# A change to a kernel

A Trainium2 kernel in raw Bass. Each change is traced through the code before it is run; then its result is given, and at the end why.

## The inputs

The reference program's inputs, by name, type and shape:

~~~text
x: float32 [64, 64, 1024]
cond_128: float32 [64, 128]
fside_S_0: float32 [64]
L0_cond_W0: float32 [128, 128]
L0_cond_b0: float32 [128]
L0_cond_W1: float32 [128, 128]
L0_cond_b1: float32 [128]
L0_cond_W2: float32 [128, 8]
L0_cond_b2: float32 [8]
L0_cond_weight: float32 [8, 64, 64, 1]
L0_cond_bias_k: float32 [8, 64]
L0_ffn_weight: float32 [1024, 1024]
L0_ffn_bias: float32 [1024]
L1_cond_weight: float32 [64, 16, 9]
L1_cond_c_weight: float32 [64, 128]
L1_ffn_W_q: int32 [1024, 1024]
L1_ffn_scale: float16 [1024, 8]
L1_ffn_zero: float16 [1024, 8]
L1_ffn_bias: float16 [1024]
~~~

## The kernel

This version passes the check below. Parts that the changes do not touch are left out, as marked.

~~~python
import concourse.bass as bass
from concourse import mybir
from contextlib import ExitStack
def adaln_ffn_kernel(nc, x, cond, fside, cw0, cb0, cw1, cb1, cw2, cb2, cwk, cbk,
                     f0w, f0b, convw, ctxw, f1q, f1s, f1z, f1b, out):
    fp32, bf16, fp16 = mybir.dt.float32, mybir.dt.bfloat16, mybir.dt.float16
    i32, i16 = mybir.dt.int32, mybir.dt.int16
    ALU, ACT, AX = mybir.AluOpType, mybir.ActivationFunctionType, mybir.AxisListType
    B, C, L = x.shape
    P = 128
    T = B * C // P
    NB = P // C
    K = cwk.shape[0]
    D = cond.shape[1]
    CG, TAPS = convw.shape[1], convw.shape[2]
    G = C // CG
    R8 = P // CG
    S = L // R8
    PAD = TAPS // 2
    KT = L // P
    NG = f1s.shape[1]
    H = 512
    Q4 = H // 2
    BG = NB * G
    SW = S + 2
# ... lines 26 to 28 left out
    x_t = x.rearrange("(t b) c l -> t (b c) l", b=NB)
    out_t = out.rearrange("(t b) c l -> t (b c) l", b=NB)
    ctx = ExitStack()
    with ctx:
        def sb(name, shape, dt):
            return ctx.enter_context(nc.sbuf_tensor(name, shape, dt))
        def sem(name):
            return ctx.enter_context(nc.semaphore(name))
        split_d = nc.dram_tensor("split_rows", (2, P, R8 * SW * 2), fp16, kind="Internal").ap()
        Y = sb("Y", [P, T * L], fp32)
        f0T = sb("f0T", [P, KT, L], bf16)
        f1T = sb("f1T", [P, KT, L], fp16)
        work = sb("work", [P, 9232], fp32)
# ... lines 42 to 46 left out
        stat = sb("stat", [P, 48], fp32)
        def slot(n, k=1):
            return Y[:, n * L:(n + k) * L]
        def slot_dyn(t):
            return Y[:, bass.ds(t * L, L)]
        def mix_src(h, par, b):
            rows = pair[h][par * C:(par + 1) * C, :]
            return rows.rearrange("p (m c t b) -> p b t c m", m=2, c=KC // 2, t=T)[:, b]
        def mix_dst(h, par, b):
            rows = mixw[b * C:(b + 1) * C, :, b * C:(b + 1) * C]
            return rows.rearrange("p t (h c m o) -> p h o t c m", h=2, c=KC // 2, m=2)[:, h, par]
        def held(eng, value):
            return value if isinstance(value, int) else eng.snap(value)
        def w0c(r):
            return fixed[:, (r % 2) * H:(r % 2 + 1) * H].bitcast(bf16)
        def w1i(n):
            return (slot(16 + n) if n < 5 else work[:, (n * L):(n + 1) * L]).bitcast(i32)
        def w1c(n):
            at = (8 * L, 7 * L, W0_SLOT, W0_SLOT, W0_SLOT + 1, 8 * L, 5 * L, 6 * L)[n]
            words = slot(at)[:, n % 2 * H:(n % 2 + 1) * H] if 2 <= n < 5 else work[:, at:at + H]
            return words.bitcast(fp16)
        mixw = work[:, 0:T * P].rearrange("p (t m) -> p t m", t=T)
        KC = P // K
        KF = C * C // KC
        KR = K * KC
        wkf = work[0:KR, 5 * L:5 * L + KF]
        attM = work[0:KR, 6 * L:6 * L + KC * B].rearrange("p (c b) -> p c b", c=KC)
        idle_rows = f1T[:, 0, 0:H]
        wide_taps = f0T[:, 0, 0:CG * R8 * 4].bitcast(fp32).rearrange("p (c j) -> p c j", c=CG)
        tapsf = slot(21)
        taps_rows = slot(22).rearrange("p (w c r) -> p w c r", w=R8, c=CG)
        mlp = slot(23)
        W0_SLOT = 24
        w0f = slot(W0_SLOT, 8).rearrange("p (r l) -> p r l", r=R8)
        wz = [work[:, 4096 + n * H:4096 + (n + 1) * H].bitcast(bf16) for n in range(2)]
        mw0, mw1 = mlp[:, 0:128], mlp[:, 128:256]
        emb, ctw = mlp[0:B, 256:384], mlp[:, 384:512]
# ... lines 84 to 107 left out
        o += BG * SW
        y1s = [work[:, o + n * L:o + (n + 1) * L].bitcast(fp16).rearrange("p (e k m) -> p e k m", e=2, k=KT)
               for n in range(2)]
        NS = 3 * TAPS
        NC = NS + 2
        shifted = work[0:NC, o:o + L]
        b1_row = work[0:1, o + L:o + L + H].bitcast(fp16)
        b1_wide = fixed[0:1, :]
        assert o + 2 * L <= 8704
        ctxcol = consts[:, 0:T]
        window = consts[:, 32:32 + 2 * R8]
        windowp = consts[:, 48:72].bitcast(fp16).rearrange("p (u e) -> p e u", e=3)
        windowc = consts[:, 48:72].bitcast(fp16)
        tapcols = consts[:, 84:84 + 2 * NC]
        tapsum, tapsum2 = tapcols[:, 0:NS:3], tapcols[:, 1:NS:3]
        combT = work[0:NC, 8704:8704 + 2 * P]
        aggcol = consts[:, 144:144 + T]
        groups = [(0, 1), (1, 1), (2, 2)] + [g for r in range(1, R8) for g in ((3 * r + 1, 2), (3 * r + 3, 1))]
        groups += [(25, 2), (27, 2), (29, 1), (30, 1), (31, 1)]
        groups[-1:] = [(31, 0), (31, 1)]
        NGRP = len(groups)
        amax_t = stat[:, 0:NGRP]
        part_max, w_part = stat[:, 40:41], stat[:, 33:34]
        w_rows = stat[:, 20:20 + R8]
        x_inv, w_inv = stat[:, 36:37], stat[:, 37:38]
        x_mul, w_mul = stat[:, 38:39], stat[:, 39:40]
        acc_neg = stat[:, 42:43]
        x_wide = consts[:, 80:81]
        nmax, rsum, rinv = stat[0:B, 43:44], stat[0:B, 44:45], stat[0:B, 45:46]
        gelu_probe = stat[:, 41:42]
        w_all, x_all = stat[0:1, 46:47], stat[0:1, 47:48]
        ones = work[0:1, 8960:8960 + P]
        ident_b = small[:, 0:P].bitcast(bf16)
        ident_h = small[:, P:2 * P]
        pair = [ctx.enter_context(nc.psum_tensor(f"pair{n}", [P, 2 * H], fp32)) for n in range(4)]
        ps = [pair[n // 2][:, (n % 2) * H:(n % 2 + 1) * H] for n in range(8)]
        def turned_taps(q):
            return tapsf[:, q * H:(q + 1) * H].rearrange("p (r f a) -> p f r a", r=R8 // 2, a=CG)
        def taps_part(e, q):
            return taps16[:, e, :, :, 4 * q:4 * q + 4].rearrange("p h g r a -> p (h g) r a")
        ld = {n: sem("ld_" + n) for n in ("emb", "mw0", "mw1", "mw2", "ctw", "mbk", "wk", "fcol", "zs", "b0", "b1",
                                          "convw", "window")}
        ld_w0 = [sem(f"ld_w0_{n}") for n in range(R8)]
        ld_f1 = [sem(f"ld_f1_{n}") for n in range(KT)]
        ld_x = [sem(f"ld_x{n}") for n in range(T)]
# ... lines 153 to 156 left out
        window_zero = sem("window_zero")
# ... lines 158 to 171 left out
        mix_mm = sem("mix_mm")
        placed_act = sem("placed_act")
# ... lines 174 to 176 left out
        w1_less = sem("w1_less")
# ... lines 178 to 189 left out
        w0q = sem("w0q")
# ... lines 191 to 219 left out
        lo_done = sem("lo_done")
        moved_sp = [sem(f"moved_sp{b}") for b in range(NB)]
        moved_pool = [sem(f"moved_pool{b}") for b in range(NB)]
        split_out = sem("split_out")
        split_in = sem("split_in")
        conv_done = sem("conv_done")
        yhi_done = sem("yhi_done")
        ylo_done = sem("ylo_done")
        seeded = sem("seeded")
        f1_done = sem("f1_done")
        res_done = sem("res_done")
        stored = sem("stored")
        turns0 = {3 * r + 7: r for r in range(R8)}
        turns1 = {3 * n + 8: n for n in range(KT - 2)}
        turn_order = []
        for t in range(T):
            if t in turns0:
                turn_order.append(("w0", turns0[t]))
            if t in turns1:
                turn_order.append(("w1", turns1[t]))
        turn_order += [("w1", KT - 2), ("w1", KT - 1)]
        def turn_at(kind, n):
            return turn_order.index((kind, n))
        def split_row(g):
            return split[g * CG:(g + 1) * CG].rearrange("p r s e -> p (r s e)")
        def conv_row(g):
            return convin[:, g].rearrange("p s e -> p (s e)")
        block = ctx.enter_context(nc.Block())
        @block.sync
        def _(sp):
            row = lambda a: a.rearrange("(a n) -> a n", a=1)
            f0_rows = f0w.rearrange("(r s) l -> s r l", r=R8)
            def load_mixing(t):
                sp.dma_start(slot(t), x_t[t]).then_inc(ld_x[t], 16)
            def load_w0(r):
                sp.dma_start(w0f[:, r, :], f0_rows[:, r, :]).then_inc(ld_w0[r], 16)
            def load_w1(n):
                sp.dma_start(w1i(n), f1q[n * P:(n + 1) * P, :]).then_inc(ld_f1[n], 16)
# ... lines 258 to 274 left out
            for n in range(7):
# ... lines 276 to 278 left out
                if n == 5:
                    sp.wait_ge(mix_mm, 2)
                    sp.wait_ge(mlp_mm, 6)
                load_w1(n)
# ... lines 283 to 286 left out
            load_mixing(15)
            sp.wait_ge(taps_split, 4)
            load_mixing(21)
            load_mixing(22)
            for t in range(16, 21):
                sp.wait_ge(w1_less, t - 15)
                load_mixing(t)
            sp.wait_ge(wT_mm, turn_at("w1", 1) + 1)
            load_w1(7)
            sp.wait_ge(ctx_done, 2)
            sp.wait_ge(agg_done, 2)
            load_mixing(23)
            for r in range(R8):
                sp.wait_ge(w0q, r + 1)
                if r < 2:
                    sp.wait_ge(wT_mm, turn_at("w1", 3 + r) + 1)
                load_mixing(W0_SLOT + r)
            def load_x(t, n):
                sp.dma_start(slot_dyn(t), x_t[t]).then_inc(ld_x2[n], 16)
            def store(t):
                sp.wait_ge(res_done, 2 * t + 2)
                sp.wait_ge(x_step, 4)
                sp.dma_start(out_t[t], slot_dyn(t)).then_inc(stored, 16)
            def turn_q(t, n):
                sp.wait_ge(q_done, t - 2)
                sp.wait_ge(x_step, 4)
                load_x(t, n)
                sp.dma_start_transpose(out=qT[n], in_=qn[n]).then_inc(qT_in[n], 16)
            def turn(t, n, conv_read):
                both, back = held(sp, 2 * t + 2), held(sp, 16 * t - 16)
                if conv_read is not None:
                    conv_read = held(sp, conv_read)
                sp.wait_ge(lo_done, both)
                sp.dma_start(split_d[n], split.rearrange("p r s e -> p (r s e)")).then_inc(split_out, 16)
                sp.wait_ge(split_out, back)
                if conv_read is not None:
                    sp.wait_ge(conv_done, conv_read)
                sp.dma_start(convin.rearrange("p g s e -> p g (s e)"),
                             split_d[n].rearrange("(g c) (r f) -> (c r) g f", g=BG, r=R8)).then_inc(split_in, 16)
            for t in range(2):
                sp.wait_ge(first_q, 2 * t + 2)
                load_x(t, t % 2)
            def move(t):
                sp.wait_ge(lo_done, 2 * t + 2)
                for b in range(NB):
                    if t:
                        sp.wait_ge(conv_done, b + 1)
                    for g in (b * G, b * G + 1):
                        sp.dma_start(conv_row(g), split_row(g)).then_inc(moved_sp[b], 16)
            move(0)
            sp.wait_ge(first_q, 6)
            sp.wait_ge(moved_sp[1], 32)
            load_x(2, 0)
            move(1)
            sp.wait_ge(f0_done, 4)
            turn_q(3, 1)
            turn(2, 0, 4)
            sp.wait_ge(f0_done, 6)
            turn_q(4, 0)
            def phase2(t, n, more):
                store(t - 3)
                turn(t, n, 2 * t)
                if more:
                    turn_q(t + 2, n)
            with sp.Fori(3, T - 2 - 1, 2) as i:
                for n in range(2):
                    phase2(i + n, 1 - n, True)
            phase2(T - 3, 1, True)
            for n in range(2):
                phase2(T - 2 + n, n, False)
            store(T - 3)
            store(T - 2)
            for n, c in enumerate((slice(0, H), slice(H, H + Q4), slice(H + Q4, L))):
                sp.wait_ge(res_done, 2 * T - 1 + n)
                sp.dma_start(out_t[T - 1, :, c], slot(T - 1)[:, c]).then_inc(stored, 16)
            sp.wait_ge(stored, 16 * (T + 2))
        @block.gpsimd
        def _(pool):
# ... lines 365 to 377 left out
            nc.gpsimd.memset(tapcols[:, NC + 2:NC + 3], 1.0).then_inc(tapcols_made, 1)
            nc.gpsimd.memset(window, 0.0).then_inc(window_zero, 1)
            nc.gpsimd.memset(windowp[:, 2], 1.0).then_inc(windowp_ones, 1)
            pool.wait_ge(ld["convw"], 32)
# ... lines 382 to 390 left out
            for r in range(R8):
                o = (r + 4) % R8
                ev = nc.gpsimd.tensor_copy(taps_rows[:, :, :, r], wide_taps[:, :, o:o + R8].rearrange("p c w -> p w c"))
            ev.then_inc(taps_made, 1)
            grp = lambda a: a.rearrange("p (g k) -> p g k", g=NG)
            wide = lambda a: a.unsqueeze(2).to_broadcast([P, NG, L // NG])
            def times_w1(n):
                pool.wait_ge(zs_ev, 1)
                pool.wait_ge(w1_less, n + 1)
                nc.gpsimd.tensor_tensor(grp(w1c(n)), grp(w1c(n)), wide(scale_of(n)), ALU.mult).then_inc(w1d, 1)
            def round_w0(r):
                if r >= 2:
                    pool.wait_ge(wT_mm, turn_at("w0", r - 2) + 1)
                pool.wait_ge(w_chain, 3 * r + 3)
                nc.gpsimd.tensor_tensor(w0c(r), w0f[:, r, :], wz[r % 2], ALU.subtract).then_inc(w0q, 1)
            for q in range(2):
                pool.wait_ge(taps_ev, 1)
                nc.gpsimd.tensor_copy(taps_part(0, q), turned_taps(q)).then_inc(taps_split, 1)
            for q in range(2):
                pool.wait_ge(taps_split, q + 1)
                nc.gpsimd.tensor_tensor(taps_part(1, q), turned_taps(q), taps_part(0, q), ALU.subtract)\
                    .then_inc(taps_split, 1)
            win_src = f0b.rearrange("(s r) -> s r", r=R8)
            for r in range(R8):
                round_w0(r)
                times_w1(r)
                if r == 0:
                    pool.wait_ge(window_zero, 1)
                    pool.dma_start(window[:, PAD:PAD + R8], win_src).then_inc(ld["window"], 16)
                    pool.dma_start(window[1:P, 0:PAD], win_src[0:P - 1, R8 - PAD:R8]).then_inc(ld["window"], 16)
                    pool.dma_start(window[0:P - 1, PAD + R8:], win_src[1:P, 0:PAD]).then_inc(ld["window"], 16)
            pool.wait_ge(ld["window"], 48)
            nc.gpsimd.tensor_copy(windowp[:, 0], window).then_inc(window_parts, 1)
            pool.wait_ge(window_parts, 1)
            nc.gpsimd.tensor_tensor(windowp[:, 1], window, windowp[:, 0], ALU.subtract).then_inc(window_parts, 1)
            row = lambda a: a.rearrange("(a n) -> a n", a=1)
            pool.wait_ge(w1_less, KT)
            pool.dma_start(b1_row, row(f1b)).then_inc(ld["b1"], 16)
            pool.wait_ge(w0q, R8)
            pool.wait_ge(wT_mm, turn_at("w0", R8 - 1) + 1)
            pool.wait_ge(ld["b1"], 16)
            nc.gpsimd.tensor_copy(b1_wide, b1_row).then_inc(b1_cast, 1)
            pool.wait_ge(wT_mm, 2 * KT)
# ... lines 434 to 447 left out
        def _(act):
# ... lines 449 to 455 left out
            act.wait_ge(mlp_mm, 1)
            nc.scalar.copy(embT, ps[0][:, 0:B]).then_inc(mlp_ev, 1)
            act.wait_ge(mlp_mm, 2)
            nc.scalar.activation(h0T, ps[1][:, 0:B], ACT.Gelu).then_inc(mlp_ev, 1)
            act.wait_ge(mlp_mm, 3)
            nc.scalar.activation(h1T, ps[2][:, 0:B], ACT.Gelu).then_inc(mlp_ev, 1)
            act.wait_ge(mlp_ev, 4)
            nc.scalar.activation(ex, ps[3][0:B, 0:K], ACT.Exp, bias=nmax, accum_out=rsum).then_inc(mlp_ev, 1)
            nc.scalar.copy(ident_b, ident[:, :]).then_inc(ident_cast, 1)
            nc.scalar.copy(ident_h, ident[:, :]).then_inc(ident_cast, 1)
            act.wait_ge(mixw_zero, 4)
            for m in range(2):
                act.wait_ge(mix_mm, m + 1)
                for par in range(2 - m):
                    for b in range(NB):
                        ev = nc.scalar.copy(mix_dst(m, par, b), mix_src(m, par, b))
                ev.then_inc(placed_act, 1)
            cols = lambda a, r: a[r, 0:B].rearrange("p (t b) -> p b t", b=NB)
            act.wait_ge(mlp_mm, 6)
            for b in range(NB):
                r = slice(b * C, (b + 1) * C)
                nc.scalar.copy(aggcol[r, :], ps[6][r, 320:384].rearrange("p (t b) -> p b t", b=NB)[:, b])\
                    .then_inc(agg_done, 1)
            def keep_mixed(t):
                for h in range(2 if t == T - 1 else 1):
                    c = slice(h * H, (h + 1) * H) if t == T - 1 else slice(0, L)
                    act.wait_ge(mixed, t + 1 + h)
                    nc.scalar.activation(slot(t)[:, c], pair[t % 2][:, c], ACT.Identity, bias=aggcol[:, t:t + 1])\
                        .then_inc(mixed_ev, 1)
            def keep_turned(dst, dt, at):
                act.wait_ge(wT_mm, at + 1)
                pb = ps[4 + at % 2][:, :].bitcast(dt).rearrange("p (k q) -> p k q", k=KT)
                nc.scalar.copy(dst, pb).then_inc(wT_ev, 1)
            def keep_w0(r):
                keep_turned(f0T[:, :, r * P:(r + 1) * P], bf16, turn_at("w0", r))
            def keep_w1(n):
                keep_turned(f1T[:, :, n * P:(n + 1) * P], fp16, turn_at("w1", n))
            def scale_w0(r):
                if r >= 2:
                    act.wait_ge(w0q, r - 1)
                nc.scalar.activation(wz[r % 2], w0f[:, r, :], ACT.Copy, scale=w_mul).then_inc(w0v, 1)
            def scaled(t, n=None):
                if n is None:
                    act.wait_ge(first_q, 6)
                else:
                    act.wait_ge(q_done, t - 3)
                nc.scalar.activation(expo[1 if n is None else n], slot_dyn(t), ACT.Copy, scale=x_wide).then_inc(wide_done, 1)
                nc.scalar.activation(slot_dyn(t), slot_dyn(t), ACT.Copy, scale=x_mul).then_inc(v_done, 1)
            def first_scaled(t):
                for h in range(2):
                    c = slice(h * H, (h + 1) * H)
                    act.wait_ge(x_step, 2)
                    if t == 0:
                        act.wait_ge(first_wide, h + 1)
                    nc.scalar.activation(slot(t)[:, c], slot(t)[:, c], ACT.Copy, scale=x_mul).then_inc(first_v, 1)
            def keep_first_q(t, h):
                pb = ps[(6 if t == 2 else 4) + h][:, 0:H // 2].bitcast(bf16).rearrange("p (k m) -> p k m", k=KT // 2)
                act.wait_ge(q_turned, 2 * t + h + 1)
                if t == 2:
                    act.wait_ge(f0_done, 2)
                nc.scalar.copy(qT[t % 2][:, 4 * h:4 * h + 4, :], pb).then_inc(qT_in[t % 2], 8)
            def hi(t):
                v = slot_dyn(t).rearrange("p (s r) -> p r s", r=R8)
                both = held(act, 2 * t + 2)
                act.wait_ge(x1_done, both)
                for h in range(2):
                    if h == 0 and isinstance(t, int) and t < 3:
                        for b in range(NB if t else 0):
                            act.wait_ge(moved_sp[b], 32 * t)
                            act.wait_ge(moved_pool[b], 32 * t)
                    elif h == 0:
                        act.wait_ge(split_out, 16 * t - 32)
                    r = slice(4 * h, 4 * h + 4)
                    nc.scalar.copy(split[:, r, h:h + S, 0], v[:, r, :]).then_inc(hi_done, 1)
            def yhi(t, n):
                for b in range(NB):
                    act.wait_ge(conv_done, 2 * t + b + 1)
                    nc.scalar.copy(y1s[n][:, 0, :, b * C:(b + 1) * C].rearrange("p r (g a) -> p g r a", g=G),
                                   ps[4 + b][:, :].rearrange("p (g r a) -> p g r a", g=G, r=R8)).then_inc(yhi_done, 1)
            def keep_sums(h):
                act.wait_ge(shifted_mm, h + 1)
                nc.scalar.copy(shifted[0:NS, h * H:(h + 1) * H], ps[h][0:NS, :]).then_inc(shifted_ev, 1)
            def keep_fixed(h):
                c = slice(h * H, (h + 1) * H)
                act.wait_ge(fixed_mm, h + 1)
                nc.scalar.copy(fixed[:, c], ps[2 + h][:, :]).then_inc(fixed_ev, 1)
                act.wait_ge(wsum_mm, h + 1)
                nc.scalar.copy(wsum[:, c], ps[6 + h][:, :]).then_inc(fixed_ev, 1)
            act.wait_ge(mix_mm, 2)
            act.wait_ge(taps_mm, 1)
            nc.scalar.copy(tapsf, pair[2][:, :]).then_inc(taps_ev, 1)
            act.wait_ge(agg_done, 2)
            for t in range(T):
                keep_mixed(t)
                if t == 3:
                    act.wait_ge(zs_mm, 1)
                    nc.scalar.copy(zs, ps[6][:, 384:384 + P // 2].bitcast(fp16)).then_inc(zs_ev, 1)
                if t == 5:
                    act.wait_ge(w_step, 2)
                if t % 3 == 2 and 5 <= t <= 23:
                    scale_w0(t // 3)
                if t in turns0:
                    keep_w0(turns0[t])
                if t in turns1:
                    keep_w1(turns1[t])
                if t == 12:
                    act.wait_ge(mlp_mm, 7)
                    nc.scalar.copy(ctwT, ps[6][:, P:2 * P]).then_inc(mlp_ev, 1)
                if t == 14:
                    act.wait_ge(mlp_mm, 8)
                    act.wait_ge(ld["fcol"], 32)
                    for b in range(NB):
                        r = slice(b * C, (b + 1) * C)
                        nc.scalar.activation(ctxcol[r, :], cols(ps[6], r)[:, b], ACT.Identity, bias=fcol[r, :])\
                            .then_inc(ctx_done, 1)
                if t == 18:
                    act.wait_ge(tapsum_mm, 1)
                    nc.scalar.copy(combT, ps[7][0:NC, H - 2 * P:H]).then_inc(tapsum_made, 1)
            for n in (KT - 2, KT - 1):
                keep_w1(n)
# ... lines 576 to 594 left out
            def loop_step(t, n):
                scaled(t + 2, n)
                hi(t)
                yhi(t - 1, 1 - n)
# ... lines 599 to 608 left out
        def round_offset(dve, src, z, mul, step, n0):
            nc.vector.tensor_scalar(z.bitcast(i16), z.bitcast(i16), 0x7F80, 0x0040,
                                    ALU.bitwise_and, ALU.bitwise_or).then_inc(step, 1)
            dve.wait_ge(step, n0 + 1)
            nc.vector.tensor_scalar(z, z, 1.5 * 2.0 ** -6, FP8_STEP, ALU.max, ALU.mult).then_inc(step, 1)
            dve.wait_ge(step, n0 + 2)
            nc.vector.scalar_tensor_tensor(out=src, in0=src, scalar=mul, in1=z, op0=ALU.mult, op1=ALU.add)\
                .then_inc(step, 1)
        @block.vector
        def _(dve):
            def clear_mixw(n):
                nc.vector.memset(mixw[:, n * R8:(n + 1) * R8, :], 0.0).then_inc(mixw_zero, 1)
            nc.vector.memset(idle_rows, 0.0).then_inc(idle_zero, 1)
            clear_mixw(0)
# ... lines 623 to 628 left out
            def largest_w0(r):
                dve.wait_ge(ld_w0[r], 16)
                nc.vector.tensor_reduce(w_rows[:, r:r + 1], w0f[:, r, :], AX.X, ALU.max,
                                        apply_absolute_value=True).then_inc(w_red, 1)
            dve.wait_ge(mlp_mm, 4)
            nc.vector.tensor_reduce(nmax, ps[3][0:B, 0:K], AX.X, ALU.max, negate=True).then_inc(mlp_ev, 1)
            dve.wait_ge(mlp_ev, 5)
            nc.vector.reciprocal(rinv, rsum).then_inc(mlp_ev, 1)
# ... lines 637 to 641 left out
            for h in range(2):
                c = slice(h * KC // 2, (h + 1) * KC // 2)
                nc.vector.tensor_tensor(attM[:, c], ps[6][0:KR, 256:256 + B].unsqueeze(1).to_broadcast([KR, KC // 2, B]),
                                        own_c[:, c].unsqueeze(2).to_broadcast([KR, KC // 2, B]), ALU.mult)\
                    .then_inc(mlp_ev, 1)
            def scales(inv, mul, src, step):
                nc.vector.tensor_scalar(inv, src, 1e-12, 1.0 / FP8_MAX, ALU.max, ALU.mult).then_inc(step, 1)
                dve.wait_ge(step, 1)
                nc.vector.reciprocal(mul, inv).then_inc(step, 1)
                dve.wait_ge(step, 2)
            def place_last():
                dve.wait_ge(mixw_zero, 4)
                dve.wait_ge(mix_mm, 2)
                for b in range(NB):
                    ev = nc.vector.tensor_copy(mix_dst(1, 1, b), mix_src(1, 1, b))
                ev.then_inc(placed_dve, 1)
            def largest_mixed(n):
                t, k = groups[n]
                if t < T - 1:
                    dve.wait_ge(mixed_ev, t + k)
                    part = slot(t, k)
                else:
                    dve.wait_ge(mixed_ev, T + k)
                    part = slot(t)[:, k * H:(k + 1) * H]
                nc.vector.tensor_reduce(stat[:, n:n + 1], part, AX.X, ALU.max,
                                        apply_absolute_value=True).then_inc(mixed_red, 1)
            def less_w1(n):
                dve.wait_ge(zs_ev, 1)
                dve.wait_ge(ld_f1[n], 16)
                if 2 <= n < 5:
                    dve.wait_ge(w0q, n // 4 + 1)
                if n == 5:
                    dve.wait_ge(wT_mm, turn_at("w1", 0) + 1)
                if n >= 6:
                    dve.wait_ge(w1_less, n)
                grp = lambda a: a.rearrange("p (g k) -> p g k", g=NG)
                zero = zero_of(n).unsqueeze(2).to_broadcast([P, NG, L // NG])
                nc.vector.tensor_tensor(grp(w1c(n)), grp(w1i(n)), zero, ALU.subtract).then_inc(w1_less, 1)
            largest_w0(0)
            largest_w0(1)
            dve.wait_ge(ld["convw"], 32)
            dve.wait_ge(tapcols_made, 3)
            for part in (tapsum, tapsum2):
                nc.vector.tensor_reduce(part, convraw.rearrange("p c k -> p k c"), AX.X, ALU.add)\
                    .then_inc(tapsum_red, 1)
            place_last()
            for r in range(2, R8):
                largest_w0(r)
            dve.wait_ge(w_red, R8)
            nc.vector.tensor_reduce(w_part, w_rows, AX.X, ALU.max).then_inc(w_red, 1)
            largest_mixed(0)
            dve.wait_ge(w_pe, 1)
            nc.vector.tensor_reduce(w_all, ps[7][0:1, 0:P], AX.X, ALU.max).then_inc(w_red, 1)
            largest_mixed(1)
            dve.wait_ge(w_pe, 2)
            scales(w_inv, w_mul, ps[7][:, 128:129], w_step)
            nc.vector.tensor_scalar(wz[0], w0f[:, 0, :], w_mul, None, ALU.mult).then_inc(w0v_first, 1)
            dve.wait_ge(w0v_first, 1)
            for r in range(R8):
                if r:
                    dve.wait_ge(w0v, r)
                round_offset(dve, w0f[:, r, :], wz[r % 2], w_mul, w_chain, 3 * r)
                less_w1(r)
                if r:
                    largest_mixed(2 * r + 1)
                largest_mixed(2 * r + 2)
            for n in range(2 * R8 + 1, NGRP):
                largest_mixed(n)
            dve.wait_ge(mixed_red, NGRP)
            nc.vector.tensor_reduce(part_max, amax_t, AX.X, ALU.max).then_inc(mixed_red, 1)
            dve.wait_ge(x_pe, 1)
            nc.vector.tensor_reduce(x_all, ps[7][0:1, 0:P], AX.X, ALU.max).then_inc(mixed_red, 1)
            dve.wait_ge(x_pe, 2)
            scales(x_inv, x_mul, ps[7][:, 128:129], x_step)
            def first_widen(t):
                for h in range(2):
                    c = slice(h * H, (h + 1) * H)
                    if t == 2:
                        dve.wait_ge(first_q, 2)
                    if t == 0:
                        nc.vector.tensor_scalar(expo[0][:, c], slot(0)[:, c], x_mul, FP8_STEP, ALU.mult, ALU.mult)\
                            .then_inc(first_wide, 1)
                    else:
                        dve.wait_ge(first_v, 2 * t + h + 1)
                        nc.vector.tensor_scalar(expo[t % 2][:, c], slot(t)[:, c], FP8_STEP, None, ALU.mult)\
# ... lines 727 to 745 left out
            def offset(t, n):
                dve.wait_ge(wide_done, t - 2)
                z = expo[n].bitcast(i16)
                nc.vector.tensor_scalar(z, z, 0x7F80, 0x0040, ALU.bitwise_and, ALU.bitwise_or).then_inc(q_step, 1)
                dve.wait_ge(q_step, 2 * t - 5)
                dve.wait_ge(v_done, t - 2)
                nc.vector.scalar_tensor_tensor(out=slot_dyn(t), in0=expo[n], scalar=FP8_LEAST, in1=slot_dyn(t),
                                               op0=ALU.max, op1=ALU.add).then_inc(q_step, 1)
            def quantise(t, n, ge):
                dve.wait_ge(qT_in[n], ge)
                dve.wait_ge(q_step, 2 * t - 4)
                nc.vector.scalar_tensor_tensor(out=qn[n], in0=expo[n], scalar=FP8_LEAST, in1=slot_dyn(t), op0=ALU.max,
                                               op1=ALU.subtract).then_inc(q_done, 1)
            def residual0(t, n, ge):
                dve.wait_ge(ld_x2[n], ge)
                for h in range(2):
                    dve.wait_ge(f0_done, 2 * t + h + 1)
                    v = Y[:, bass.ds(t * L + h * H, H)]
                    nc.vector.scalar_tensor_tensor(out=v, in0=ps[h][:, :], scalar=acc_neg, in1=v, op0=ALU.mult,
                                                   op1=ALU.add).then_inc(x1_done, 1)
            def lo(t):
                v = slot_dyn(t).rearrange("p (s r) -> p r s", r=R8)
                for h in range(2):
                    dve.wait_ge(hi_done, 2 * t + h + 1)
                    r = slice(4 * h, 4 * h + 4)
                    s = slice(h, h + S)
                    nc.vector.tensor_tensor(split[:, r, s, 1], v[:, r, :], split[:, r, s, 0], ALU.subtract)\
                        .then_inc(lo_done, 1)
            def ylo(t, n):
                for b in range(NB):
                    dve.wait_ge(yhi_done, 2 * t + b + 1)
                    part = lambda e: y1s[n][:, e, :, b * C:(b + 1) * C].rearrange("p r (g a) -> p g r a", g=G)
                    nc.vector.tensor_tensor(part(1), ps[4 + b][:, :].rearrange("p (g r a) -> p g r a", g=G, r=R8),
                                            part(0), ALU.subtract).then_inc(ylo_done, 1)
            def residual1(t, h):
                dve.wait_ge(f1_done, 2 * t + h + 1)
                v = Y[:, bass.ds(t * L + h * H, H)]
                nc.vector.tensor_tensor(v, ps[2 + h][:, :], v, ALU.add).then_inc(res_done, 1)
            def seed(t, h, first=False):
                if not first:
                    dve.wait_ge(res_done, 2 * t - 1 + h)
                c = slice(h * H, (h + 1) * H)
                nc.vector.scalar_tensor_tensor(out=ps[2 + h][:, :], in0=wsum[:, c], scalar=ctxcol[:, bass.ds(t, 1)],
                                               in1=fixed[:, c], op0=ALU.mult, op1=ALU.add).then_inc(seeded, 1)
# ... lines 790 to 813 left out
            seed(1, 0)
            def step(t, n, ge, more=True):
                residual1(t - 3, 1)
                if more:
                    offset(t + 1, 1 - n)
                    quantise(t + 1, 1 - n, ge if n else ge - 16)
                seed(t - 2, 1)
                residual0(t, n, ge)
                lo(t)
                residual1(t - 2, 0)
                ylo(t - 1, 1 - n)
                seed(t - 1, 0)
# ... lines 826 to 849 left out
        def _(pe):
            mm = nc.tensor.matmul
            def keep_clock(n, cols=P):
                for _ in range(n):
                    mm(ps[7][:, 0:cols], idle_rows[:, 0:P], idle_rows[:, 0:cols], start=True, stop=True)
# ... lines 855 to 863 left out
            pe.wait_ge(mlp_ev, 1)
            mm(ps[1][:, 0:B], mw0, embT, start=False, stop=True).then_inc(mlp_mm, 1)
            pe.wait_ge(ld["mw1"], 32)
            mm(ps[2][:, 0:B], mb1, ones[0:1, 0:B], start=True, stop=False)
            pe.wait_ge(mlp_ev, 2)
            mm(ps[2][:, 0:B], mw1, h0T, start=False, stop=True).then_inc(mlp_mm, 1)
            pe.wait_ge(ld["mw2"], 32)
            mm(ps[3][0:B, 0:K], ones[0:1, 0:B], rowb, start=True, stop=False)
            pe.wait_ge(mlp_ev, 3)
            mm(ps[3][0:B, 0:K], h1T, mw2, start=False, stop=True).then_inc(mlp_mm, 1)
            keep_clock(16)
            pe.wait_ge(mlp_ev, 7)
            nc.tensor.transpose(ps[6][0:KR, 256:256 + B], attR, ident[0:B, 0:B]).then_inc(mlp_mm, 1)
            def turned_tap_rows(ws):
                pe.wait_ge(taps_made, 3)
                for w in ws:
                    last = nc.tensor.transpose(pair[2][:, w * P:(w + 1) * P],
                                               taps_rows[:, w].rearrange("p c r -> p (c r)"), ident[:, :])
                if w == R8 - 1:
                    last.then_inc(taps_mm, 1)
            keep_clock(8)
            pe.wait_ge(ld["wk"], 16)
            for h in range(2):
                pe.wait_ge(mlp_ev, 8 + h)
                for m in range(2):
                    last = mm(ps[2 * h + m][:, :], wkf[:, m * 2 * C:(m + 1) * 2 * C],
                              attM[:, h * KC // 2:(h + 1) * KC // 2].rearrange("p c b -> p (c b)"),
                              start=True, stop=True)
                last.then_inc(mix_mm, 1)
            turned_tap_rows(range(R8))
            pe.wait_ge(ld["mbk"], 32)
            mm(ps[6][:, 320:384], mbk2, attM[:, 0, :], start=True, stop=True).then_inc(mlp_mm, 1)
            def mixed_tile(t):
                pe.wait_ge(ld_x[t], 16)
                if t >= 2:
                    pe.wait_ge(mixed_ev, t - 1)
                for h in range(2):
                    last = mm(ps[2 * (t % 2) + h][:, :], mixw[:, t, :], slot(t)[:, h * H:(h + 1) * H],
                              start=True, stop=True)
                    if h or t == T - 1:
                        last.then_inc(mixed, 1)
                    if t == 3 and h == 0:
                        pe.wait_ge(w_red, R8 + 2)
                        mm(ps[7][:, 128:129], ones, w_all, start=True, stop=True).then_inc(w_pe, 1)
            def turned(at, dt, src, idt):
                if at >= 2:
                    pe.wait_ge(wT_ev, at - 1)
                else:
                    pe.wait_ge(taps_ev, 1)
                pb = ps[4 + at % 2][:, :].bitcast(dt)
                for k in range(KT):
                    last = nc.tensor.transpose(pb[:, k * P:(k + 1) * P], src(k), idt)
                last.then_inc(wT_mm, 1)
            def turned0(r):
                pe.wait_ge(ident_cast, 3)
                pe.wait_ge(w0q, r + 1)
                turned(turn_at("w0", r), bf16, lambda k: w0c(r)[:, k * P:(k + 1) * P], ident_b)
            def turned1(n):
                pe.wait_ge(w1d, n + 1)
                turned(turn_at("w1", n), fp16, lambda k: w1c(n)[:, bass.ds(R8 - 1 - k, S, R8)], ident_h)
            pe.wait_ge(placed_act, 2)
            pe.wait_ge(placed_dve, 1)
            for t in range(T):
                mixed_tile(t)
                if t == 2:
                    pe.wait_ge(w_red, R8 + 1)
                    nc.tensor.transpose(ps[7][0:1, 0:P], w_part, ident[:, :]).then_inc(w_pe, 1)
                if t == 3:
                    pe.wait_ge(ident_cast, 3)
                    pe.wait_ge(agg_done, 2)
                    pe.wait_ge(ld["zs"], 32)
                    for z in range(2):
                        for g in range(NG):
                            o8 = (z * NG + g) * KT
                            last = nc.tensor.transpose(ps[6][:, 384:384 + P // 2].bitcast(fp16)[:, o8:o8 + KT],
                                                       zst[:, z, g::NG], ident_h[0:KT, 0:KT])
                    last.then_inc(zs_mm, 1)
                if t == 11:
                    pe.wait_ge(ld["ctw"], 32)
                    nc.tensor.transpose(ps[6][:, P:2 * P], ctw, ident[:, :]).then_inc(mlp_mm, 1)
                if t == 13:
                    pe.wait_ge(mlp_ev, 10)
                    mm(ps[6][:, 0:B], ctwT, embT, start=True, stop=True).then_inc(mlp_mm, 1)
                if t == 17:
                    pe.wait_ge(w_step, 2)
                    pe.wait_ge(tapsum_red, 2)
                    for k in range(2):
                        last = nc.tensor.transpose(ps[7][0:NC, H - (2 - k) * P:H - (1 - k) * P],
                                                   tapcols[:, k * NC:(k + 1) * NC], ident[:, :])
                    last.then_inc(tapsum_mm, 1)
                if t in turns0:
                    turned0(turns0[t])
                if t in turns1:
                    turned1(turns1[t])
            def turned_first_q(t, h):
                pb = ps[(6 if t == 2 else 4) + h][:, 0:H // 2].bitcast(bf16)
                pe.wait_ge(first_q, 2 * t + h + 1)
                if t == 1:
                    pe.wait_ge(qT_in[0], 8 * h + 8)
                if t == 2:
                    pe.wait_ge(fixed_ev, 2 * h + 2)
                for k in range(4):
                    at = (4 * h + k) * P
                    last = nc.tensor.transpose(pb[:, k * P:(k + 1) * P], qn[t % 2][:, at:at + P], ident_b)
                last.then_inc(q_turned, 1)
            def keep_clock_wide(n):
                for _ in range(n):
                    mm(ps[5][:, :], ident_b, f0T[:, 0, 0:H], start=True, stop=True)
            def first_ffn0(t, n, before):
                for kh in range(2):
                    pe.wait_ge(qT_in[n], before + 8 * kh + 8)
                    for h in range(2):
# ... lines 976 to 983 left out
                        if kh:
                            last.then_inc(f0_done, 1)
            def ffn0(t, n, ge):
                pe.wait_ge(qT_in[n], ge)
                for h in range(2):
                    pe.wait_ge(x1_done, 2 * t - 1 + h)
                    for k in range(KT):
                        last = mm(ps[h][:, :], qT[n][:, k, :], f0T[:, k, h * H:(h + 1) * H],
                                  start=(k == 0), stop=(k == KT - 1))
                    last.then_inc(f0_done, 1)
            def conv(t, first=False):
                if not (isinstance(t, int) and t < 2):
                    pe.wait_ge(split_in, 16 * t - 16)
                for b in range(NB):
                    if isinstance(t, int) and t < 2:
                        pe.wait_ge(moved_sp[b], 32 * t + 32)
                        pe.wait_ge(moved_pool[b], 32 * t + 32)
                    if not first:
                        pe.wait_ge(ylo_done, 2 * t - 1 + b)
                    for g in range(G):
                        parts = [(xp, wp, h) for xp, wp in ((0, 0), (0, 1), (1, 0)) for h in range(2)]
                        for j, (xp, wp, h) in enumerate(parts):
                            last = mm(ps[4 + b][:, g * P:(g + 1) * P], convin[:, b * G + g, h:h + S, xp],
                                      taps16[:, wp, h, g].rearrange("p r a -> p (r a)"),
                                      start=(j == 0), stop=(j == len(parts) - 1))
                    last.then_inc(conv_done, 1)
            def ffn1(t, n, h):
                pe.wait_ge(ylo_done, 2 * t + 2)
                pe.wait_ge(seeded, 2 * t + 1 + h)
                for e in range(2):
                    for k in range(KT):
                        last = mm(ps[2 + h][:, :], y1s[n][:, e, k, :], f1T[:, k, h * H:(h + 1) * H],
                                  start=False, stop=(e == 1 and k == KT - 1), skip_group_check=True)
                last.then_inc(f1_done, 1)
            def weight_sums(h, ks):
                c = slice(h * H, (h + 1) * H)
                for k in ks:
                    last = mm(ps[h][0:NS, :], windowc[:, 3 * (R8 - 1 - k):3 * (R8 - 1 - k) + NS], f1T[:, k, c],
                              start=(k == 0), stop=(k == KT - 1))
                if ks[-1] == KT - 1:
                    last.then_inc(shifted_mm, 1)
            def fixed_part(h):
                pe.wait_ge(shifted_ev, h + 1)
                mm(ps[2 + h][:, :], combT[:, 0:P], shifted[:, h * H:(h + 1) * H], start=True, stop=True)\
                    .then_inc(fixed_mm, 1)
            def wsum_part(h):
                mm(ps[6 + h][:, :], combT[:, P:2 * P], shifted[:, h * H:(h + 1) * H], start=True, stop=True)\
                    .then_inc(wsum_mm, 1)
# ... lines 1032 to 1037 left out
            weight_sums(0, range(0, 5))
            pe.wait_ge(mixed_red, NGRP + 1)
            nc.tensor.transpose(ps[7][0:1, 0:P], part_max, ident[:, :]).then_inc(x_pe, 1)
            weight_sums(0, range(5, KT))
            pe.wait_ge(mixed_red, NGRP + 2)
            mm(ps[7][:, 128:129], ones, x_all, start=True, stop=True).then_inc(x_pe, 1)
            pe.wait_ge(wT_ev, 2 * KT)
            weight_sums(1, range(KT))
# ... lines 1046 to 1066 left out
            def step(t, n, ge, first=False):
                if not first:
                    ffn0(t, n, ge)
                ffn1(t - 2, n, 0)
                conv(t - 1)
                ffn1(t - 2, n, 1)
# ... lines 1073 to 1081 left out
            for n in range(2):
                pe.wait_ge(seeded, 2 * T + n)
                for e in range(2):
                    for k in range(KT):
                        last = mm(ps[3 * (1 - n)][:, 0:Q4], y1s[1][:, e, k, :],
                                  f1T[:, k, H + n * Q4:H + (n + 1) * Q4],
                                  start=False, stop=(e == 1 and k == KT - 1), skip_group_check=True)
                last.then_inc(f1_done, 1)
_INS = ['x', 'cond_128', 'fside_S_0', 'L0_cond_W0', 'L0_cond_b0', 'L0_cond_W1', 'L0_cond_b1', 'L0_cond_W2',
        'L0_cond_b2', 'L0_cond_weight', 'L0_cond_bias_k', 'L0_ffn_weight', 'L0_ffn_bias', 'L1_cond_weight',
        'L1_cond_c_weight', 'L1_ffn_W_q', 'L1_ffn_scale', 'L1_ffn_zero', 'L1_ffn_bias']
def kernel(**inputs):
# ... lines 1094 to 1099 left out
    for name in _INS:
        a = _np.ascontiguousarray(inputs[name])
        arrays[f"in_{name}_dram"] = a
        args.append(nc.dram_tensor(f"in_{name}_dram", a.shape, _mybir.dt.from_np(a.dtype), kind="ExternalInput").ap())
    out = nc.dram_tensor("out_dram", inputs['x'].shape, _mybir.dt.float32, kind="ExternalOutput").ap()
# ... lines 1105 to 1107 left out
~~~

## The check

Each version is built for the chip and then run in the instruction-level simulator with its race detector on. The run must end, and the outputs must be finite and agree with the reference within bounds. A version can fail by a data race, a semaphore race, a deadlock, NaN or inf, wrong values, a read of memory that it has not written, or a refusal by the build. The simulator fills memory that was never written with NaN and refuses most reads of bytes that still belong to an earlier tile.

## Change 1, to the kernel above

~~~diff
--- before.py
+++ after.py
@@ -61,6 +61,8 @@
             return fixed[:, (r % 2) * H:(r % 2 + 1) * H].bitcast(bf16)
         def w1i(n):
             return (slot(16 + n) if n < 5 else work[:, (n * L):(n + 1) * L]).bitcast(i32)
+        def last_raw(h):
+            return work[:, (5 + h) * L + H:(6 + h) * L]
         def w1c(n):
             at = (8 * L, 7 * L, W0_SLOT, W0_SLOT, W0_SLOT + 1, 8 * L, 5 * L, 6 * L)[n]
             words = slot(at)[:, n % 2 * H:(n % 2 + 1) * H] if 2 <= n < 5 else work[:, at:at + H]
@@ -122,9 +124,10 @@
         tapsum, tapsum2 = tapcols[:, 0:NS:3], tapcols[:, 1:NS:3]
         combT = work[0:NC, 8704:8704 + 2 * P]
         aggcol = consts[:, 144:144 + T]
-        groups = [(0, 1), (1, 1), (2, 2)] + [g for r in range(1, R8) for g in ((3 * r + 1, 2), (3 * r + 3, 1))]
-        groups += [(25, 2), (27, 2), (29, 1), (30, 1), (31, 1)]
-        groups[-1:] = [(31, 0), (31, 1)]
+        beside = [[(0, 1), (1, 1)], [(2, 1)]]
+        cycle_groups = [[(3, 2), (5, 2)], [(7, 2), (9, 2)], [(11, 2), (13, 2)], [(15, 2), (17, 2)], [(19, 2), (21, 2)],
+                        [(23, 2), (25, 1)], [(26, 2), (28, 1)], [(29, 2), (31, 0), (31, 1)]]
+        groups = [g for c in beside + cycle_groups for g in c]
         NGRP = len(groups)
         amax_t = stat[:, 0:NGRP]
         part_max, w_part = stat[:, 40:41], stat[:, 33:34]
@@ -229,8 +232,8 @@
         f1_done = sem("f1_done")
         res_done = sem("res_done")
         stored = sem("stored")
-        turns0 = {3 * r + 7: r for r in range(R8)}
-        turns1 = {3 * n + 8: n for n in range(KT - 2)}
+        turns0 = {3 * r + 8: r for r in range(R8)}
+        turns1 = {3 * n + 9: n for n in range(KT - 2)}
         turn_order = []
         for t in range(T):
             if t in turns0:
@@ -296,11 +299,14 @@
             sp.wait_ge(ctx_done, 2)
             sp.wait_ge(agg_done, 2)
             load_mixing(23)
-            for r in range(R8):
+            for r in range(R8 - 1):
                 sp.wait_ge(w0q, r + 1)
                 if r < 2:
                     sp.wait_ge(wT_mm, turn_at("w1", 3 + r) + 1)
                 load_mixing(W0_SLOT + r)
+            for h in range(2):
+                sp.wait_ge(w1_less, 6 + h)
+                sp.dma_start(last_raw(h), x_t[T - 1, :, h * H:(h + 1) * H]).then_inc(ld_x[T - 1], 16)
             def load_x(t, n):
                 sp.dma_start(slot_dyn(t), x_t[t]).then_inc(ld_x2[n], 16)
             def store(t):
@@ -335,7 +341,6 @@
                         sp.dma_start(conv_row(g), split_row(g)).then_inc(moved_sp[b], 16)
             move(0)
             sp.wait_ge(first_q, 6)
-            sp.wait_ge(moved_sp[1], 32)
             load_x(2, 0)
             move(1)
             sp.wait_ge(f0_done, 4)
@@ -411,14 +416,13 @@
                 nc.gpsimd.tensor_tensor(taps_part(1, q), turned_taps(q), taps_part(0, q), ALU.subtract)\
                     .then_inc(taps_split, 1)
             win_src = f0b.rearrange("(s r) -> s r", r=R8)
+            pool.wait_ge(window_zero, 1)
+            pool.dma_start(window[:, PAD:PAD + R8], win_src).then_inc(ld["window"], 16)
+            pool.dma_start(window[1:P, 0:PAD], win_src[0:P - 1, R8 - PAD:R8]).then_inc(ld["window"], 16)
+            pool.dma_start(window[0:P - 1, PAD + R8:], win_src[1:P, 0:PAD]).then_inc(ld["window"], 16)
             for r in range(R8):
                 round_w0(r)
                 times_w1(r)
-                if r == 0:
-                    pool.wait_ge(window_zero, 1)
-                    pool.dma_start(window[:, PAD:PAD + R8], win_src).then_inc(ld["window"], 16)
-                    pool.dma_start(window[1:P, 0:PAD], win_src[0:P - 1, R8 - PAD:R8]).then_inc(ld["window"], 16)
-                    pool.dma_start(window[0:P - 1, PAD + R8:], win_src[1:P, 0:PAD]).then_inc(ld["window"], 16)
             pool.wait_ge(ld["window"], 48)
             nc.gpsimd.tensor_copy(windowp[:, 0], window).then_inc(window_parts, 1)
             pool.wait_ge(window_parts, 1)
@@ -466,9 +470,8 @@
             act.wait_ge(mixw_zero, 4)
             for m in range(2):
                 act.wait_ge(mix_mm, m + 1)
-                for par in range(2 - m):
-                    for b in range(NB):
-                        ev = nc.scalar.copy(mix_dst(m, par, b), mix_src(m, par, b))
+                for par, b in ((0, 0), (0, 1), (1, 0))[:3 - m]:
+                    ev = nc.scalar.copy(mix_dst(m, par, b), mix_src(m, par, b))
                 ev.then_inc(placed_act, 1)
             cols = lambda a, r: a[r, 0:B].rearrange("p (t b) -> p b t", b=NB)
             act.wait_ge(mlp_mm, 6)
@@ -480,6 +483,8 @@
                 for h in range(2 if t == T - 1 else 1):
                     c = slice(h * H, (h + 1) * H) if t == T - 1 else slice(0, L)
                     act.wait_ge(mixed, t + 1 + h)
+                    if t == T - 1:
+                        act.wait_ge(w0q, R8)
                     nc.scalar.activation(slot(t)[:, c], pair[t % 2][:, c], ACT.Identity, bias=aggcol[:, t:t + 1])\
                         .then_inc(mixed_ev, 1)
             def keep_turned(dst, dt, at):
@@ -547,7 +552,7 @@
             act.wait_ge(agg_done, 2)
             for t in range(T):
                 keep_mixed(t)
-                if t == 3:
+                if t == 4:
                     act.wait_ge(zs_mm, 1)
                     nc.scalar.copy(zs, ps[6][:, 384:384 + P // 2].bitcast(fp16)).then_inc(zs_ev, 1)
                 if t == 5:
@@ -651,9 +656,9 @@
                 dve.wait_ge(step, 2)
             def place_last():
                 dve.wait_ge(mixw_zero, 4)
-                dve.wait_ge(mix_mm, 2)
-                for b in range(NB):
-                    ev = nc.vector.tensor_copy(mix_dst(1, 1, b), mix_src(1, 1, b))
+                for m, b in ((0, 1), (1, 0), (1, 1)):
+                    dve.wait_ge(mix_mm, m + 1)
+                    ev = nc.vector.tensor_copy(mix_dst(m, 1, b), mix_src(m, 1, b))
                 ev.then_inc(placed_dve, 1)
             def largest_mixed(n):
                 t, k = groups[n]
@@ -690,9 +695,10 @@
             dve.wait_ge(w_red, R8)
             nc.vector.tensor_reduce(w_part, w_rows, AX.X, ALU.max).then_inc(w_red, 1)
             largest_mixed(0)
+            largest_mixed(1)
             dve.wait_ge(w_pe, 1)
             nc.vector.tensor_reduce(w_all, ps[7][0:1, 0:P], AX.X, ALU.max).then_inc(w_red, 1)
-            largest_mixed(1)
+            largest_mixed(2)
             dve.wait_ge(w_pe, 2)
             scales(w_inv, w_mul, ps[7][:, 128:129], w_step)
             nc.vector.tensor_scalar(wz[0], w0f[:, 0, :], w_mul, None, ALU.mult).then_inc(w0v_first, 1)
@@ -702,11 +708,8 @@
                     dve.wait_ge(w0v, r)
                 round_offset(dve, w0f[:, r, :], wz[r % 2], w_mul, w_chain, 3 * r)
                 less_w1(r)
-                if r:
-                    largest_mixed(2 * r + 1)
-                largest_mixed(2 * r + 2)
-            for n in range(2 * R8 + 1, NGRP):
-                largest_mixed(n)
+                for g in cycle_groups[r]:
+                    largest_mixed(groups.index(g))
             dve.wait_ge(mixed_red, NGRP)
             nc.vector.tensor_reduce(part_max, amax_t, AX.X, ALU.max).then_inc(mixed_red, 1)
             dve.wait_ge(x_pe, 1)
@@ -894,15 +897,15 @@
             pe.wait_ge(ld["mbk"], 32)
             mm(ps[6][:, 320:384], mbk2, attM[:, 0, :], start=True, stop=True).then_inc(mlp_mm, 1)
             def mixed_tile(t):
-                pe.wait_ge(ld_x[t], 16)
+                pe.wait_ge(ld_x[t], 32 if t == T - 1 else 16)
                 if t >= 2:
                     pe.wait_ge(mixed_ev, t - 1)
                 for h in range(2):
-                    last = mm(ps[2 * (t % 2) + h][:, :], mixw[:, t, :], slot(t)[:, h * H:(h + 1) * H],
-                              start=True, stop=True)
+                    raw = last_raw(h) if t == T - 1 else slot(t)[:, h * H:(h + 1) * H]
+                    last = mm(ps[2 * (t % 2) + h][:, :], mixw[:, t, :], raw, start=True, stop=True)
                     if h or t == T - 1:
                         last.then_inc(mixed, 1)
-                    if t == 3 and h == 0:
+                    if t == 4 and h == 0:
                         pe.wait_ge(w_red, R8 + 2)
                         mm(ps[7][:, 128:129], ones, w_all, start=True, stop=True).then_inc(w_pe, 1)
             def turned(at, dt, src, idt):
@@ -925,10 +928,10 @@
             pe.wait_ge(placed_dve, 1)
             for t in range(T):
                 mixed_tile(t)
-                if t == 2:
+                if t == 3:
                     pe.wait_ge(w_red, R8 + 1)
                     nc.tensor.transpose(ps[7][0:1, 0:P], w_part, ident[:, :]).then_inc(w_pe, 1)
-                if t == 3:
+                if t == 4:
                     pe.wait_ge(ident_cast, 3)
                     pe.wait_ge(agg_done, 2)
                     pe.wait_ge(ld["zs"], 32)
~~~

### Trace

1. Hunks in order, with L=1024, H=512, T=32, R8=KT=8.
   - `last_raw(h)`: new view of `work`, columns 5632:6144 (h=0) and 6656:7168 (h=1).
   - `groups`: rebuilt from `beside` and `cycle_groups`; touches `NGRP`, `amax_t`, `mixed_red`.
   - `turns0`/`turns1`: each one tile later.
   - sync: slots 24..30 loaded as before; tile 31 goes to `last_raw` in two DMAs on `ld_x[31]`, after `w1_less` 6 and 7.
   - sync: `wait_ge(moved_sp[1], 32)` removed before `load_x(2, 0)`.
   - gpsimd: window DMAs moved ahead of the `round_w0` loop.
   - scalar: copies out of `pair[0]`/`pair[1]` cut to 3+2; `keep_mixed(31)` waits `w0q` 8; zs copy moved to t=4.
   - vector: `place_last` takes (m,b) = (0,1),(1,0),(1,1) with par 1; one more `largest_mixed` up front; per-cycle groups.
   - tensor: tile 31 reads `last_raw`; `w_pe`, zs steps one tile later.

2. `last_raw` bytes. `w1i(5)` is work 5120:6144, `w1i(6)` 6144:7168, `w1i(7)` 7168:8192. `w1c(5)` is 8192:8704, `w1c(6)` 5120:5632, `w1c(7)` 6144:6656. So `last_raw(0)` is the upper half of `w1i(5)`, whose only reader is `less_w1(5)`; that raises `w1_less` to 6, which sync waits for. `last_raw(1)` is the upper half of `w1i(6)`, read by `less_w1(6)`, which raises it to 7. The converted halves written beside them are disjoint. Closed by `sp.wait_ge(w1_less, 6 + h)`.

3. Could a later tenant overwrite `last_raw` before `mixed_tile(31)` reads it? `shifted` and `y1s` are written after sums that PE issues after tile 31; the skill states matmuls complete in program order. The gpsimd part after `pool.wait_ge(wT_mm, 2 * KT)` follows `turned1(7)`, which PE issues after tile 31. That leaves sync's DMAs into `convin`, which wait for `lo_done` and so follow tile 31, and `b1_row`, loaded after `w1_less` 8 at column o+1024 of partition 0. `o` is set in left-out lines. The pairs `expo`, `qn`, `qT` (six of 512) plus `split` and `convin` (1040 each) would give 5152, putting `b1_row` at 6176, on top of a live `w1c(7)`; the passing code cannot have that. One further 1024-word tenant gives o=6176 and `b1_row` 7200:7712, clear of 7168. This stays an estimate, but points to no overlap.

4. Tile 31 counts. Two DMAs add 16 each to `ld_x[31]`; PE waits for 32, the full total, so no partial count passes. The result goes to slot 31, which is `w0f` row 7. Its last readers are `round_offset` r=7 and `round_w0(7)`; `act.wait_ge(w0q, R8)` follows both. `mixed` reaches 32 and 33, matching `t + 1 + h`.

5. Groups cover 0, 1, 2, 3-4, 5-6, 7-10, 11-14, 15-18, 19-22, 23-25, 26-28, 29-30 and both halves of 31: every tile once. NGRP is 3+14+3=20, columns 0:20, now below `w_rows` at 20. `mixed_red` thresholds use NGRP. (31,0) waits `mixed_ev` 32 and (31,1) waits 33, both produced.

6. Does the start deadlock? DVE raises `w_red` to 9, then needs `mixed_ev` 2. PE at t=3 waits `w_red` 9 and transposes; DVE makes 10, then needs `mixed_ev` 3. PE at t=4 had issued tiles 0..3 before waiting `w_red` 10, so ACT can reach 3. Then `w_pe` 2, `w_step` 2, and ACT passes its t=5 wait. zs is made at PE t=4 and read at ACT t=4; `less_w1(0)` waits `zs_ev`. No cycle.

7. The steady loop. `turn_order` keeps the same sequence, so all `turn_at` values stand; the last keys are 29 and 24, inside T.
   - ACT t=8: `scale_w0(2)` needs `w0q` 1, made before cycle 0's groups.
   - t=11: `w0q` 2 needs DVE r=1, after groups to tile 6.
   - t=17: `w0q` 4 needs r=3, after tile 14.
   - t=23: `w0q` 6 needs r=5, after tile 22, already kept.
   - t=26: `w0q` 7 needs tile 25; t=29: `w0q` 8 needs tile 28.
   - Each needed tile is below the waiting one.

   Loads: tile 20 needs `w1_less` 5 from r=4, after tile 18. Tile 25 needs `turn_at("w1", 4)+1`=10, at PE t=21. Tile 30 needs `w0q` 7. Tile 31 needs `w1_less` 7, in r=6, after tile 25. No cycle.

8. Removed `moved_sp[1]` wait. Does `load_x(2, 0)` mix counts on `ld_x2[0]` with `load_x(0, 0)`? `move(0)` first waits `lo_done` 2; `lo(0)` follows `hi(0)`, which follows `residual0(0)`, which waited for that load. Does `move(1)` mix counts on `moved_sp`? It waits `lo_done` 4, and `hi(1)` waits `moved_sp[b]` 32 for both b. Before `move(1)` the removed wait was implied.

9. Window DMAs: `window_zero` is still waited on first, and `ld["window"]` 48 is still waited on before the copy. Nothing shown uses columns 32:48 in between.

10. `mixw` placement. ACT does (0,0,0),(0,0,1),(0,1,0),(1,0,0),(1,0,1); DVE does (0,1,1),(1,1,0),(1,1,1): all eight, with disjoint destinations. PE waits `placed_act` 2 and `placed_dve` 1 before overwriting `pair[0]`.

11. Do the two engines now share a bank and quadrant? For m=0, par 1, `mix_src` takes `pair[0]` partitions 64:128 with b innermost, so both halves span the same two banks. ACT reads b=0 there and DVE reads b=1, with only `mix_mm` 1 before both. Previously DVE read only `pair[1]` rows 64:128 while ACT read rows 0:64. The Trainium skill says even read against read on one bank and quadrant collides on silicon. Here nothing orders the two. ACT reaches that half third, after two other copies; DVE takes its half first among its three, though `tapsum` reductions precede it. So an overlap in time is possible, not certain. As memory accesses, two reads are no data race; whether the check counts simultaneous reads as a conflict does not follow from the code.

12. Weighing: slots, counts and wait chains all close. The riskiest new access is the PSUM read pair of step 11; if it is counted, the failure is a bank conflict. The `last_raw` reuse is closed by the `w1_less` waits, with only the unseen `o` left open. The forecast is a pass, with B as the main alternative.

Verdict before the run: it passes the check (chance of passing: 66 in 100).

### Result

The version failed with a data race.

~~~text
PsumBankConflict: PSUM bank conflict (core 0): Activation READ(pair0) and the earlier DVE READ(pair0) both use PSUM bank 0, partitions 64-95, and nothing orders them: the earlier instruction is DVE instruction #16 and engine Activation is only synchronized with DVE instructions through #10.
Prior Instruction I-822 : DVE TensorCopy wait:S[mix_mm]>=1 out=[dt.float32@work_set+590913:[[9232, 64], [128, 32], [2, 16]]] in=[dt.float32@pair0_set+65537:[[1024, 64], [2, 32], [64, 8], [512, 2]]] 
Current Instruction I-457 : ACT TensorCopy out=[dt.float32@work_set+1:[[9232, 64], [128, 32], [2, 16]]] in=[dt.float32@pair0_set+65536:[[1024, 64], [2, 32], [64, 8], [512, 2]]]  update:S[placed_act]++1
~~~

## Trying a fix

Step 11 found it: I-822 is DVE's copy of `pair0` at offset 65537 (b=1) after `mix_mm` 1; I-457 is ACT's at 65536 (b=0). DVE #16 lies beyond #10, ACT's last synchronized point. DVE's shared-half copy must wait for `placed_act` 1, so it goes last.

~~~diff
--- before.py
+++ after.py
@@ -657,6 +657,8 @@
             def place_last():
                 dve.wait_ge(mixw_zero, 4)
-                for m, b in ((0, 1), (1, 0), (1, 1)):
-                    dve.wait_ge(mix_mm, m + 1)
+                dve.wait_ge(mix_mm, 2)
+                for m, b in ((1, 0), (1, 1), (0, 1)):
+                    if m == 0:
+                        dve.wait_ge(placed_act, 1)
                     ev = nc.vector.tensor_copy(mix_dst(m, 1, b), mix_src(m, 1, b))
                 ev.then_inc(placed_dve, 1)
~~~

`placed_act` 1 comes from ACT's last `pair0` copy, so DVE's read of that half follows it. In `pair1` the engines stay on different quadrants. ACT's second increment is ordered after the first, and its first round needs nothing that DVE makes in or after `place_last`, so neither a semaphore race nor a deadlock appears. The 5 to 3 division stays. The main risk is a second fault hidden so far, chiefly `b1_row` against `last_raw`, whose `o` is unprinted. Chance of passing: 85 in 100.

The patched version passed the check.

The run confirms that waiting for `placed_act` 1 orders the shared `pair[0]` half. It cures the fault and keeps scalar's five copies and vector's three. It gives up vector's start after `mix_mm` 1 and any overlap of its `pair[0]` copy with scalar's first round. The feared overlap of `b1_row` and `last_raw`, which rests on left-out lines, raised no report. The patched version was not run on a chip.

## Why change 1 failed

The rule that decides the case is that two engines may not access one PSUM bank and 32-partition quadrant without order between them, reads included; it comes from the Trainium skill's PSUM page. Before the change, scalar alone evacuated `pair[0]`, and in `pair[1]` it took rows 0-63 while vector took rows 64-127, so the engines never met in a quadrant.

A chip would be harmed if the reads overlapped in time: that page reports error 1004 and wrong data even for ScalarE read against VectorE read. The overlap is possible, not shown (chip: not run).

The trace in hindsight. Step 11 found the exact pair, the lack of ordering and the skill's rule. Its close left the deciding question open: "whether the check counts simultaneous reads as a conflict does not follow from the code". The check's text does not list a PSUM bank conflict, so that sentence was true of the page; the result shows that the check reports one as a data race. The misjudgement is in step 12, which leaned on a pass with that pair left unordered. Step 11's "possible, not certain" overlap does not matter to a check on ordering.

Step 3 rested on an estimated `o`; it stays open on the printed lines, though the patched version keeps `last_raw` and passed.

To carry over. When a change lets two of TensorE, ScalarE and VectorE use PSUM without order between them, compare the bank and 32-partition quadrant of every pair of accesses, reads included. The check reports even two unordered reads of one bank and quadrant, however disjoint their columns; on a chip they do harm when they overlap in time.
